# A change to a kernel

A Trainium2 kernel in raw Bass. Each change is traced through the code before it is run; then its result is given, and at the end why.

## The inputs

From the reference program:

~~~python
kernel_name = 'mk_decoder_preln_d4_seqx_r4_610c40'
~~~

The reference program's inputs, by name, type and shape:

~~~text
x: float32 [8, 256, 256]
ctx_1024: float32 [8, 256, 256]
mask_Bx1xSxS2_ik0: int32 [8, 1, 256, 256]
mask_Bx1xS2_ik0: int32 [8, 1, 256]
mask_BxS2_bk1: bool [8, 256]
L0_attn_in_proj_w: float32 [4864, 256]
L0_attn_in_proj_b: float32 [4864]
L0_attn_conv_w: float32 [2304, 4]
L0_attn_dt_bias: float32 [32]
L0_attn_A_log: float32 [32]
L0_attn_L: float32 [32, 15]
L0_attn_D: float32 [32]
L0_attn_norm_w: float32 [2048]
L0_attn_out_proj_w: float32 [256, 2048]
L0_attn_out_proj_b: float32 [256]
L0_xattn_Wq: float32 [256, 256]
L0_xattn_bq: float32 [256]
L0_xattn_Wk: float32 [256, 256]
L0_xattn_bk: float32 [256]
L0_xattn_Wv: float32 [256, 256]
L0_xattn_bv: float32 [256]
L0_xattn_Wo: float32 [256, 256]
L0_xattn_bo: float32 [256]
L0_ffn_gate_w: float32 [8, 256]
L0_ffn_gate_b: float32 [8]
L0_ffn_w1: float32 [8, 256, 256]
L0_ffn_b1: float32 [8, 256]
L0_ffn_w3: float32 [8, 256, 256]
L0_ffn_b3: float32 [8, 256]
L0_ffn_w2: float32 [8, 256, 256]
L0_ffn_b2: float32 [8, 256]
L0_ffn_ws1: float32 [512, 256]
L0_ffn_bs1: float32 [512]
L0_ffn_ws3: float32 [512, 256]
L0_ffn_bs3: float32 [512]
L0_ffn_ws2: float32 [256, 512]
L0_ffn_bs2: float32 [256]
L1_attn_Wq: float32 [256, 256]
L1_attn_Wk: float32 [256, 256]
L1_attn_Wv: float32 [256, 256]
L1_attn_Wo: float32 [256, 256]
L1_attn_bo: float32 [256]
L1_attn_w: float32 [16]
L1_attn_v: float32 [16]
L1_xattn_Wv: float32 [256, 256]
L1_xattn_Wk: float32 [256, 256]
L1_xattn_Wq: float32 [256, 256]
L1_xattn_Wo: float32 [256, 256]
L1_xattn_bo: float32 [256]
L1_ffn_w_gate: float32 [768, 256]
L1_ffn_w_up: float32 [768, 256]
L1_ffn_w_down: float32 [256, 768]
L2_attn_A: float32 [64]
L2_attn_B: float32 [64, 256]
L2_attn_C: float32 [256, 64]
L2_attn_D: float32 [256]
L2_attn_log_dt: float32 [256]
L2_ffn_switch_w: float32 [256, 8]
L2_ffn_switch_b: float32 [8]
L2_ffn_w1: float32 [8, 256, 1024]
L2_ffn_b1: float32 [8, 1024]
L2_ffn_w2: float32 [8, 1024, 256]
L2_ffn_b2: float32 [8, 256]
L3_attn_Wq: float32 [256, 256]
L3_attn_bq: float32 [256]
L3_attn_Wk: float32 [256, 256]
L3_attn_bk: float32 [256]
L3_attn_Wv: float32 [256, 256]
L3_attn_bv: float32 [256]
L3_attn_gamma: float32 [256]
L3_attn_beta: float32 [256]
L3_xattn_Wq: float32 [256, 512]
L3_xattn_Wkv: float32 [256, 1024]
L3_xattn_Wo: float32 [512, 256]
L3_xattn_ln_x_g: float32 [256]
L3_xattn_ln_x_b: float32 [256]
L3_xattn_ln_l_g: float32 [256]
L3_xattn_ln_l_b: float32 [256]
L3_xattn_ln_o_g: float32 [256]
L3_xattn_ln_o_b: float32 [256]
L3_ffn_gate_w: float32 [8, 256]
L3_ffn_we_gate: float32 [8, 256, 256]
L3_ffn_we_up: float32 [8, 256, 256]
L3_ffn_we_down: float32 [8, 256, 256]
L3_ffn_ws_gate: float32 [512, 256]
L3_ffn_ws_up: float32 [512, 256]
L3_ffn_ws_down: float32 [256, 512]
~~~

## The kernel

This version passes the check below. Parts that the changes do not touch are left out, as marked.

~~~python
from contextlib import ExitStack
import math
import numpy as np
import concourse.bass as bass
from concourse import mybir
P = 128
B, T, D = 8, 256, 256
N = B * T
NT = N // P
KD = D // P
TB = T // P
BLK = 512
NBLK = N // BLK
# ... lines 14 to 19 left out
ALU = mybir.AluOpType
AX = mybir.AxisListType
# ... lines 22 to 27 stand in the diff
    def __call__(self, name):
        if name not in self.by_name:
            self.by_name[name] = self.ctx.enter_context(self.nc.semaphore(f"{self.tag}_{name}"))
        return self.by_name[name]
    def clear(self):
        for s in self.by_name.values():
            self.nc.sync.sem_clear(s)
        self.nc.all_engine_barrier()
    def close(self):
        self.ctx.close()
class Ring:
    def __init__(self, sig, name, bufs):
        self.filled, self.emptied, self.bufs = sig(name + "_filled"), sig(name + "_emptied"), bufs
        self.n_in = self.n_out = 0
    def claim(self, eng):
        if self.n_in >= len(self.bufs):
            eng.wait_ge(self.emptied, self.n_in - len(self.bufs) + 1)
        self.n_in += 1
        return self.bufs[(self.n_in - 1) % len(self.bufs)]
    def fill(self, ins):
        ins.then_inc(self.filled, 1)
    def take(self, eng):
        self.n_out += 1
        eng.wait_ge(self.filled, self.n_out)
        return self.bufs[(self.n_out - 1) % len(self.bufs)]
    def empty(self, ins):
        ins.then_inc(self.emptied, 1)
class Chain:
    def __init__(self, eng, sem):
        self.eng, self.sem, self.n = eng, sem, 0
    def link(self, ins):
        self.n += 1
        ins.then_inc(self.sem, 1)
        self.eng.wait_ge(self.sem, self.n)
class Core:
    def __init__(self, nc, ctx, dram):
        self.nc, self.dram = nc, dram
        sb = lambda name, shape, dt=F32: ctx.enter_context(nc.sbuf_tensor(name, shape, dt))
# ... lines 66 to 68 left out
        self.xT = sb("x_feat", [P, KD, N])
        self.ident = sb("ident", [P, P])
        self.scattered = ctx.enter_context(nc.semaphore("rows_scattered"))
        self.returned = [ctx.enter_context(nc.semaphore(f"rows_returned{i}")) for i in range(4)]
        self.n_scattered, self.n_returned = 0, [0] * 4
        self.context_to_turn = False
# ... lines 75 to 80 stand in the diff
    def load(self, tag, pairs):
        nc, sig = self.nc, Signals(self.nc, tag)
        with nc.Block() as block:
            @block.sync
            def _(sp):
                for dst, src in pairs[0::2]:
                    sp.dma_start(dst, src).then_inc(sig("loaded_sp"), 16)
                sp.wait_ge(sig("loaded_sp"), 16 * len(pairs[0::2]))
            @block.scalar
            def _(act):
                for dst, src in pairs[1::2]:
                    act.dma_start(dst, src).then_inc(sig("loaded_act"), 16)
                if len(pairs) > 1:
                    act.wait_ge(sig("loaded_act"), 16 * len(pairs[1::2]))
# ... lines 95 to 98 left out
    sig = Signals(nc, tag)
# ... lines 100 to 102 left out
        def _(pe):
            for n in range(NBLK):
                for k in range(KD):
                    bank = ring.claim(pe)
                    for j in range(4):
                        last = nc.tensor.transpose(bank[:, j * P:(j + 1) * P], src[:, 4 * n + j, k * P:(k + 1) * P], c.ident[:])
                    ring.fill(last)
        @block.scalar
        def _(act):
            for n in range(NBLK):
                for k in range(KD):
                    bank = ring.take(act)
                    ring.empty(nc.scalar.activation(dstT[:, k, n * BLK:(n + 1) * BLK], bank[:], ACT.Copy))
    sig.clear()
    sig.close()
def normalise(c, tag, src, dst=None, dstT=None, gain=None, shift=None, eps=1e-5, loads=(), also=None, twice=False, gain_load=None):
    nc = c.nc
    sig = Signals(nc, tag)
    with ExitStack() as stack:
        sb = c.tiles(stack, tag)
        stats = sb("stats", [P, NT, 6])
        mv = sb("mv", [P, NT, 2])
        rstd = sb("rstd", [P, NT, 3])
        floor = sb("floor", [P, 1])
        var_scale, var_floor = (1.0 + eps, eps * eps) if twice else (1.0, eps)
        xs = None if dst is not None else [sb(f"xs{i}", [P, 4, D]) for i in range(2)]
# ... lines 129 to 131 left out
            def _(sp):
                if gain is not None:
                    sp.dma_start(*gain_load).then_inc(sig("gain"), 16)
                for to, come_from in loads:
                    sp.dma_start(to, come_from).then_inc(sig("loaded"), 16)
                if loads:
                    sp.wait_ge(sig("loaded"), 16 * len(loads))
# ... lines 139 to 180 left out
                def root(n):
                    ts = slice(4 * n, 4 * n + 4)
                    act.wait_ge(sig("mean_var"), n + 1)
                    nc.scalar.activation(rstd[:, ts, 1], mv[:, ts, 1], ACT.Ln, bias=floor[:, 0:1], scale=var_scale).then_inc(sig("log_var"), 1)
                    act.wait_ge(sig("log_var"), n + 1)
                    nc.scalar.activation(rstd[:, ts, 2], rstd[:, ts, 1], ACT.Exp, scale=-0.5).then_inc(sig("rstd"), 1)
# ... lines 187 to 215 left out
def routed(c, tag, top, F, gated, biases, renorm=False, capacity=None, shared=0, context=None):
    nc, w = c.nc, c.dram
    R, M, KINDS, SM = 8, F // P, 1 + gated, shared // P
    S = top * NT + R - 1
# ... lines 220 to 223 left out
    with ExitStack() as stack:
        sb = c.tiles(stack, tag)
        xn = sb("xn", [P, top, NT, W1])
        row_ids, spare_ids = sb("row_ids", [P, top, NT]), sb("spare_ids", [P, S])
        stats, mv, rstd = sb("stats", [P, NT, 6]), sb("mv", [P, NT, 2]), sb("rstd", [P, NT, 3])
# ... lines 229 to 231 left out
        ones = sb("ones", [P, R])
# ... lines 233 to 236 left out
        n_tiles, upto, before = sb("n_tiles", [P, R]), sb("upto", [P, R]), sb("before", [P, R])
# ... lines 238 to 244 left out
        xs = [sb(f"xs{i}", [P, W1]) for i in range(NX)]
# ... lines 246 to 269 left out
        sig = Signals(nc, tag)
# ... lines 271 to 283 left out
        with nc.Block() as block:
# ... lines 285 to 354 left out
                def turn(s):
                    pe.wait_ge(sig(f"xs{s % NX}"), 16 * (s // NX + 1))
                    bank = t_ring.claim(pe)
                    for k in range(KD):
                        last = nc.tensor.transpose(bank[:, k * P:(k + 1) * P], xs[s % NX][:, k * P:(k + 1) * P], c.ident[:])
                    t_ring.fill(last)
# ... lines 361 to 472 left out
                def root(n):
                    act.wait_ge(sig("var_eps"), n + 1)
                    a(rstd[:, 4 * n:4 * n + 4, 1], rstd[:, 4 * n:4 * n + 4, 0], ACT.Sqrt).then_inc(sig("std"), 1)
# ... lines 476 to 607 left out
            def _(dve):
# ... lines 609 to 728 left out
                for s in range(S + 1):
# ... lines 730 to 746 left out
                    if s:
# ... lines 748 to 753 left out
                        if biases:
                            ins = v.tensor_tensor(ys[j % 4][:], bank, down_b(j % NW), ALU.add)
# ... lines 756 to 793 left out
        sb = c.tiles(stack, tag + "_n")
        stats, mv, rstd, floor = sb("stats", [P, NT, 6]), sb("mv", [P, NT, 2]), sb("rstd", [P, NT, 2]), sb("floor", [P, 1])
        xs = [sb(f"xs{i}", [P, 4, D]) for i in range(2)]
        sig = Signals(nc, tag + "_n")
# ... lines 798 to 802 left out
            def _(sp):
                for to, come_from in first:
                    sp.dma_start(to, come_from).then_inc(sig("decay_consts"), 16)
                for to, come_from in pairs:
                    sp.dma_start(to, come_from).then_inc(sig("loaded"), 16)
                sp.wait_ge(sig("loaded"), 16 * len(pairs))
# ... lines 809 to 863 left out
            def _(pe):
                for n in range(NBLK):
                    pe.wait_ge(sig("normed"), n + 1)
                    for k in range(KD):
                        for j in range(4):
                            last = nc.tensor.transpose(c.banks[2 * n + k][:, j * P:(j + 1) * P], xs[n % 2][:, j, k * P:(k + 1) * P], c.ident[:])
                        last.then_inc(sig("transposed"), 1)
# ... lines 871 to 873 left out
                def root(n):
                    ts = slice(4 * n, 4 * n + 4)
                    act.wait_ge(sig("mean_var"), n + 1)
                    a(rstd[:, ts, 0], mv[:, ts, 1], ACT.Ln, bias=floor[:, 0:1]).then_inc(sig("log_var"), 1)
                    act.wait_ge(sig("log_var"), n + 1)
                    a(rstd[:, ts, 1], rstd[:, ts, 0], ACT.Exp, scale=-0.5).then_inc(sig("rstd"), 1)
# ... lines 880 to 914 left out
def softmax_attention(c, tag, H, rows, MQ, KT, DV, kind, scale, norm=None):
# ... lines 916 to 920 left out
    HT = P // DS
# ... lines 922 to 928 left out
    n, S = len(items), len(items[0][1])
    W = sum(nk for _, _, nk in items[0][1])
    PER_ROW = n // G
    LA, NP, NPT, NSB, RLAG = (2, 12, 8, 8, 4) if twins == 2 else (2, 6, 4, 4, 3)
    total, steps = ROWS * n, ROWS * n // G
# ... lines 934 to 941 left out
    turned = [(kind_, 0, i) for kind_, i in in_order if kind_ != "k"]
# ... lines 943 to 947 left out
    with ExitStack() as stack:
        sb = c.tiles(stack, tag)
# ... lines 950 to 959 left out
        bias = [sb(f"bias{i}", [P, TB if kind == "pairs" else 1, NK]) for i in range(2)]
# ... lines 961 to 977 left out
            stats, mv, rstd = sb("stats", [P, TB, 6]), sb("mv", [P, TB, 2]), sb("rstd", [P, TB, 3])
# ... lines 979 to 993 left out
                def _(pool):
                    for v_ in v:
                        nc.gpsimd.memset(v_[:], 0.0)
                    for e in range(twins):
                        for other in range(twins):
                            nc.gpsimd.memset(summing[:, e, other * DV:(other + 1) * DV], 1.0 if other == e else 0.0)
            sig.clear()
            sig.close()
        sig = Signals(nc, tag)
        with nc.Block() as block:
# ... lines 1004 to 1036 left out
                def claim(key):
                    i = turn_index[key]
                    if i >= 2:
                        pe.wait_ge(t_emptied(turned[i - 2]), n_emptied[turned[i - 2]])
                    return t_bank(key)
# ... lines 1042 to 1158 left out
                def take(key):
                    act.wait_ge(t_filled, turn_index[key] + 1)
                    return t_bank(key)
# ... lines 1162 to 1182 left out
                def root(r):
                    if kind == "latent":
                        act.wait_ge(sig("var_eps"), r + 1)
                        nc.scalar.activation(rstd[:, :, 1], rstd[:, :, 0], ACT.Ln).then_inc(sig("log_var"), 1)
                        act.wait_ge(sig("log_var"), r + 1)
                        nc.scalar.activation(rstd[:, :, 2], rstd[:, :, 1], ACT.Exp, scale=-0.5).then_inc(sig("std"), 1)
# ... lines 1189 to 1243 left out
            def _(dve):
# ... lines 1245 to 1252 left out
                        vec.tensor_scalar(b_[:], m_[:], 0.0, -1e20, ALU.is_equal, ALU.mult).then_inc(sig("bias"), 1)
# ... lines 1254 to 1257 left out
                        vec.tensor_scalar(b_[:, :, 0:T], b_[:, :, 0:T], 3e38, None, ALU.mult).then_inc(sig("bias"), 1)
# ... lines 1259 to 1275 left out
                def scale_mask(g):
# ... lines 1277 to 1281 left out
                    if causal:
                        ins = vec.scalar_tensor_tensor(out=s[:], in0=bank[:, 0:W], scalar=1e-18, in1=rhat[:, items[i][0], :],
# ... lines 1284 to 1335 left out
                    vec.tensor_tensor(xr, xr, y[:], ALU.add).then_inc(sig("added"), 1)
# ... lines 1337 to 1389 left out
        sb = c.tiles(stack, "L2x")
        xb, cb, v = ([sb(f"{n}{i}", [P, TB, D]) for i in range(k)] for n, k in (("xb", 3), ("cb", 2), ("v", 3)))
        mask = [sb(f"mask{i}", [P, T], I32) for i in range(2)]
        bias = [sb(f"bias{i}", [P, T]) for i in range(2)]
# ... lines 1394 to 1396 left out
        sig = Signals(nc, "L2x")
# ... lines 1398 to 1406 left out
                def _(sp):
                    for r in range(ROWS):
                        if r >= 2:
                            sp.wait_ge(sig("bias"), r - 1)
                        sp.dma_start(mask[r % 2][:], w["mask_keys"][row_of(r)].to_broadcast([P, T])).then_inc(sig(f"mask{r % 2}"), 16)
# ... lines 1412 to 1471 left out
                        vec.tensor_tensor(xr, xr, y[i % 2][:], ALU.add).then_inc(sig("added"), 1)
# ... lines 1473 to 1478 left out
                            vec.tensor_scalar(bias[r % 2][:], mask[r % 2][:], -16e9, None, ALU.mult).then_inc(sig("bias"), 1)
# ... lines 1480 to 1496 left out
        sb = c.tiles(stack, "L3xn")
# ... lines 1498 to 1501 left out
def layer1_ffn(c):
    nc, w = c.nc, c.dram
    I = 768
    MI = I // P
# ... lines 1506 to 1510 left out
    with ExitStack() as stack:
        sb = c.tiles(stack, "L1f")
# ... lines 1513 to 1524 left out
        def scale_of(ch, vec, t, factor=None):
# ... lines 1526 to 1537 left out
        def clip(ch, vec, a, low=True):
# ... lines 1539 to 1541 left out
        sig = Signals(nc, "L1f")
        with nc.Block() as block:
# ... lines 1544 to 1551 left out
                def turn(n):
                    pe.wait_ge(sig("dequantised"), ORDER.index(n) + 1)
                    for i, o0, o1 in pieces(n):
                        bank = turned.claim(pe)
                        for o in range(o0, o1):
                            last = nc.tensor.transpose(bank[:, (o - o0) * P:(o - o0 + 1) * P], nat[n][:, o, i * P:(i + 1) * P], c.ident[:])
                        turned.fill(last)
# ... lines 1559 to 1635 left out
            def _(pool):
                for i, n in enumerate(("x", "gate", "up", "mix", "out")):
                    pool.wait_ge(sig("maxima"), i + 1)
                    nc.gpsimd.partition_all_reduce(s[n][:, 0:1], s[n][:, 0:1], P, bass.bass_isa.ReduceOp.max).then_inc(sig("reduced"), 1)
            @block.vector
            def _(dve):
# ... lines 1642 to 1701 left out
                vec.tensor_reduce(s["mix"][:, 0:1], mx[:, 0, :], AX.X, ALU.max).then_inc(sig("maxima"), 1)
                dve.wait_ge(sig("reduced"), 3)
                scale_of(ch, vec, s["up"])
                vec.sem_inc(sig("scale_up"), 1)
# ... lines 1706 to 1709 left out
                vec.sem_inc(sig("scale_mix"), 1)
# ... lines 1711 to 1720 left out
                vec.tensor_reduce(s["out"][:, 0:1], mx[:, 1, :], AX.X, ALU.max).then_inc(sig("maxima"), 1)
                dve.wait_ge(sig("reduced"), 5)
                scale_of(ch, vec, s["out"], factor=s["up"][:, 0:1])
                vec.sem_inc(sig("scale_out"), 1)
                def add(q):
                    dve.wait_ge(sig("y"), q + 1)
                    xs = c.x[:, 2 * q:2 * q + 2, :].rearrange("p t d -> p (t d)")
                    vec.scalar_tensor_tensor(out=xs, in0=c.banks[q % 6][:], scalar=s["out"][:, 1:2], in1=xs,
                                             op0=ALU.mult, op1=ALU.add).then_inc(sig("y_added"), 1)
                for q in range(N // OUT):
                    dve.wait_ge(sig("out_rounded"), q + 1)
                    clip(ch, vec, gate[:, :, q * OUT:(q + 1) * OUT])
                    vec.sem_inc(sig("out_q"), 1)
# ... lines 1734 to 1736 left out
                    add(q)
# ... lines 1738 to 1879 stand in the diff
    nc, w = c.nc, c.dram
    H, DH = 16, 16
    SHIFT = 0.21
    with ExitStack() as stack:
        sb = c.tiles(stack, "L3a")
        xn = sb("xn", [P, NT, D])
# ... lines 1886 to 1888 left out
        ones, diag = sb("ones", [P, P]), sb("blockdiag", [P, P])
# ... lines 1890 to 1894 left out
        row = lambda n: w[n].rearrange("(a n) -> a n", a=1)
# ... lines 1896 to 1899 left out
        sig = Signals(nc, "L3a")
        with nc.Block() as block:
            qk_banks, v_bank, sum_bank, turned_bank, kv_bank, out_bank = c.banks[0:2], c.banks[2], c.banks[3], c.banks[4], c.banks[5], c.banks[6]
            @block.tensor
            def _(pe):
                mm = nc.tensor.matmul
                def project(r):
                    x = lambda k, t: c.xT[:, k, r * T + t * P:r * T + (t + 1) * P]
                    for t in range(TB):
# ... lines 1909 to 1912 left out
                        mm(qk_banks[t][:], ones[0:1, :], bqk[0:1, :], start=False, stop=True).then_inc(sig("qk"), 1)
# ... lines 1914 to 1986 left out
            def _(dve):
# ... lines 1988 to 2016 left out
                def residual(r):
                    res, z, stats, mv, rstd = res_r[r % 2], z_r[r % 2], stats_r[r % 2], mv_r[r % 2], rstd_r[r % 2]
# ... lines 2019 to 2031 left out
                def finish(r):
                    res, mv, rstd = res_r[r % 2], mv_r[r % 2], rstd_r[r % 2]
# ... lines 2034 to 2055 left out
def layer0_xattn(c):
    nc, w = c.nc, c.dram
    H, DH, G = 16, 16, 4
    STEPS = H // G
    with ExitStack() as stack:
        sb = c.tiles(stack, "L0x")
# ... lines 2062 to 2065 left out
        ones, twin = sb("ones", [P, P]), sb("twin", [P, 2])
# ... lines 2067 to 2071 left out
        eq, rq, ek, rk = sb("eq", [P, KD, T]), sb("rq", [P, KD, T]), sb("ek", [P, TB, D]), sb("rk", [P, TB, D])
        den = [sb(f"den{i}", [P, KD, T]) for i in range(2)]
# ... lines 2074 to 2085 stand in the diff
                    nc.gpsimd.memset(k2_[:], 0.0)
            @block.vector
            def _(dve):
# ... lines 2089 to 2094 stand in the diff
            with nc.Block() as block:
                s_ring = Ring(sig, "s", c.banks[0:G])
                acc = c.banks[4:6]
                a_ring, d_ring = Ring(sig, "a", [c.banks[6]]), Ring(sig, "d", [c.banks[7]])
# ... lines 2099 to 2107 stand in the diff
                            for kd in range(KD):
                                last = mm(bank[:, m * T:(m + 1) * T], weights[:, kd, m * P:(m + 1) * P], src[r % 2][:, kd, :],
                                          start=(kd == 0), stop=(kd == KD - 1))
                        ring.fill(last)
# ... lines 2112 to 2128 left out
                    def scores(u):
                        r, gi = divmod(u, STEPS)
# ... lines 2131 to 2140 left out
                    def weigh(u):
                        r, gi = divmod(u, STEPS)
# ... lines 2143 to 2146 left out
                        pe.wait_ge(s_ring.emptied, (u + 1) * G)
# ... lines 2148 to 2159 left out
                    for u in range(total + 1):
                        r, gi = divmod(u, STEPS)
# ... lines 2162 to 2173 left out
                        if gi == 2 and r + 1 < ROWS:
                            pe.wait_ge(sig("sliced"), 2 * (r + 2))
                            features(r + 1, a_ring, wq, xb)
# ... lines 2177 to 2182 stand in the diff
                def _(act):
                    a = nc.scalar.activation
                    def cut(r):
                        a(xb[r % 2][:], c.xT[:, :, bass.ts(row_of(r), T)], ACT.Copy).then_inc(sig("sliced"), 1)
                        a(cb[r % 2][:], c.ctxT[:, :, bass.ts(row_of(r), T)], ACT.Copy).then_inc(sig("sliced"), 1)
                    cut(0)
                    cut(1)
                    for r in range(ROWS):
# ... lines 2191 to 2193 left out
                        for m in range(KD):
                            part = bank[:, m * T:(m + 1) * T]
# ... lines 2196 to 2198 left out
                        act.wait_ge(a_ring.emptied, a_ring.n_out)
                        a(eq[:], eq[:], ACT.Exp, scale=-1.0).then_inc(sig("exp_q"), 1)
# ... lines 2201 to 2203 left out
                        for m in range(KD):
                            for e in range(2):
                                last = a(v[r % 2][:, e, m, :], bank[:, m * T:(m + 1) * T], ACT.Identity, bias=bvt[:, e, m:m + 1], scale=twin[:, e:e + 1])
                        a_ring.empty(last)
                        act.wait_ge(a_ring.emptied, a_ring.n_out)
                        act.sem_inc(sig("v"), 1)
                        act.wait_ge(sig("k_min"), r + 1)
# ... lines 2211 to 2216 stand in the diff
                    def keys(r):
                        pool.wait_ge(sig("exp_q"), r + 1)
                        tt(q[r % 2][:], rq[:], eq[:], ALU.add).then_inc(sig("q"), 1)
                        pool.wait_ge(sig("k"), r + 1)
                        for e in range(2):
# ... lines 2222 to 2229 stand in the diff
                    wide = lambda a: a[:].unsqueeze(1).to_broadcast([P, TB, D])
                    by_token = lambda bank: bank[:].rearrange("p (t d) -> p t d", t=TB)
                    flat = lambda a: a[:].rearrange("p t d -> p (t d)")
                    def raw_keys(r):
                        bank = d_ring.take(dve)
                        d_ring.empty(vec.tensor_tensor(rk[:], by_token(bank), wide(bk), ALU.add))
                        dve.wait_ge(d_ring.emptied, d_ring.n_out)
# ... lines 2237 to 2241 left out
                    def divide(r):
                        dve.wait_ge(sig("inverse"), KD * (r + 1))
                        dve.wait_ge(sig("weighted"), STEPS * (r + 1))
                        for t in range(TB):
                            ts = slice(t * P, (t + 1) * P)
                            vec.tensor_tensor(cT[:, :, ts], acc[t][:, 0:D].rearrange("p (m t) -> p m t", m=KD), den[r % 2][:, :, ts],
                                              ALU.mult).then_inc(sig("cT"), 1)
                    def denominators(r):
                        bank, d = d_ring.take(dve), den[r % 2]
                        d_ring.empty(vec.tensor_tensor(d[:], q[r % 2][:], bank[:].rearrange("p (m t) -> p m t", m=KD), ALU.mult))
                        dve.wait_ge(d_ring.emptied, d_ring.n_out)
# ... lines 2253 to 2257 left out
                    def add(r):
                        bank = d_ring.take(dve)
                        if r:
                            dve.wait_ge(sig("added"), r)
                        d_ring.empty(vec.tensor_tensor(y[:], by_token(bank), wide(bo), ALU.add))
                        dve.wait_ge(d_ring.emptied, d_ring.n_out)
                        xr = c.x[:, bass.ts(row_of(r), TB), :]
                        vec.tensor_tensor(xr, xr, y[:], ALU.add).then_inc(sig("added"), 1)
                    def masks(u):
                        if u >= 2:
                            dve.wait_ge(sig("weighted"), u - 1)
# ... lines 2269 to 2274 stand in the diff
                        r, gi = divmod(u, STEPS)
                        if gi == 3 and r + 1 < ROWS:
                            raw_keys(r + 1)
                        masks(u)
                        if gi == 0:
                            if r:
                                divide(r - 1)
# ... lines 2282 to 2287 stand in the diff
                            keys(r + 1)
                    divide(ROWS - 1)
                    add(ROWS - 1)
            sig.clear()
        sig.close()
def layer0_attn(c):
# ... lines 2294 to 2297 left out
    NPX, NPH = MX // 2, H // 2
# ... lines 2299 to 2331 left out
    with ExitStack() as stack:
        sb = c.tiles(stack, "L0a")
# ... lines 2334 to 2342 left out
        ones, tiny = near[:, 1, :], sb("tiny", [P, 1])
        row = lambda n: w[n].rearrange("(a n) -> a n", a=1)
# ... lines 2345 to 2355 left out
        pre, sp = sb("pre", [P, 2, MH, T]), sb("sp", [P, 2, MH, T])
# ... lines 2357 to 2364 left out
        ex = [sb(f"ex{i}", [P, 2, T]) for i in range(3)]
        xs = [sb(f"xs{i}", [P, TB, T]) for i in range(2)]
# ... lines 2367 to 2371 left out
        stats, mv, rstd = sb("stats", [P, NT, 6]), sb("mv", [P, NT, 2]), sb("rstd", [P, NT, 3])
        normed = lambda n, j: xs[j // 2][:, j % 2, :] if n == 3 else (yzT if n == 1 else zT)[:, j, :]
        sig = Signals(nc, "L0a")
# ... lines 2375 to 2418 left out
                def claim(key):
                    i = index[key]
                    if i >= 3:
                        taken(pe, order[i - 3])
                    return bank_of(key)
# ... lines 2424 to 2451 left out
                def turn(rho, p):
                    bank = claim(("XT", rho, p))
                    pe.wait_ge(sig("silu"), chunk(rho, p) + 1)
                    for t in range(TB):
                        for j in range(2):
                            last = tp(bank[:, t * T + j * P:t * T + (j + 1) * P], xf[chunk(rho, p) % 4][:, j, t * P:(t + 1) * P], c.ident[:])
                    last.then_inc(sig("misc"), 1)
# ... lines 2459 to 2562 left out
                def empty(ins, key):
                    ins.then_inc(emptied_by(key), 1)
# ... lines 2565 to 2759 left out
                def empty(ins, key):
                    ins.then_inc(emptied_by(key), 1)
# ... lines 2762 to 2963 left out
def pack(inputs):
    i = {k: np.asarray(v) for k, v in inputs.items()}
    a = {}
    def rows(w):
# ... lines 2968 to 2979 left out
    spread = lambda v: np.broadcast_to(v[:, None, :], (v.shape[0], P, v.shape[1]))
# ... lines 2981 to 2999 left out
def pack_attention(i, a, rows, cols, tr):
# ... lines 3001 to 3017 left out
    a["L3x_ln"] = np.stack([cols(i[f"L3_xattn_ln_{n}"]) for n in ("l_g", "l_b", "x_g", "x_b")], 1)
# ... lines 3019 to 3021 left out
        a[f"L1f_{n}"] = i[f"L1_ffn_w_{n}"].reshape(o // P, P, k).transpose(1, 0, 2)
# ... lines 3023 to 3028 stand in the diff
    a["L3a_bqk"] = np.concatenate([i["L3_attn_bq"], i["L3_attn_bk"]])
    a["L3a_gamma"], a["L3a_beta"] = i["L3_attn_gamma"], i["L3_attn_beta"]
    freq = (1.0 / 10000.0 ** (np.arange(0, D, 2, dtype=np.float32) / D)).astype(np.float32)
    ang = np.arange(T, dtype=np.float32)[:, None] * freq
    paired = lambda e, o: np.stack([e, o], -1).reshape(TB, P, D).transpose(1, 0, 2).astype(np.float32)
# ... lines 3034 to 3056 left out
    for k in range(7):
        for j in range(P >> (k + 1)):
            start, half = j << (k + 1), 1 << k
# ... lines 3060 to 3082 left out
        sig = Signals(nc, "last")
        with nc.Block() as block:
            @block.sync
            def _(sp):
                sp.dma_start(out, c.x[:]).then_inc(sig("stored"), 16)
                sp.wait_ge(sig("stored"), 16)
# ... lines 3089 to 3094 left out
    dram = {k: nc.dram_tensor(f"in_{k}", v.shape, mybir.dt.from_np(v.dtype), kind="ExternalInput").ap()
            for k, v in arrays.items()}
# ... lines 3097 to 3101 left out
~~~

## The check

Each version is built for the chip and then run in the instruction-level simulator with its race detector on. The run must end, and the outputs must be finite and agree with the reference within bounds. A version can fail by a data race, a semaphore race, a deadlock, NaN or inf, wrong values, a read of memory that it has not written, or a refusal by the build. The simulator fills memory that was never written with NaN and refuses most reads of bytes that still belong to an earlier tile. The race detector takes semaphore waits and drains, with what follows from them, as order. Queue order serves between TensorE's matmuls and transposes, except in the row-tile case below; on another engine it does not order a compute instruction's write after an earlier compute instruction's read, whatever the distance. It also counts as data races, when nothing orders them, two engines on one PSUM bank and 32-partition quadrant, reads included; two matmuls from different row tiles of one tiling mode into one bank and quadrant; and two Pool instructions in which different Q7 cores both read or both write the same 16 partitions, the cores being counted from each operand's start partition. A wait on an engine's compute instruction covers its earlier compute instructions. Most reads of SBUF or PSUM bytes last written under another tensor's name are refused, padding included.

## Change 1, to the kernel above

~~~diff
--- before.py
+++ after.py
@@ -22,6 +22,7 @@
 ROWS = 8
 SPARE = (2 * NT + 7) * P
 ROUND = 12582912.0
+TAPS, TAP_GROUPS = 64, 4
 class Signals:
     def __init__(self, nc, tag):
         self.nc, self.tag, self.ctx, self.by_name = nc, tag, ExitStack(), {}
@@ -75,6 +76,7 @@
         self.kv_rows = nc.dram_tensor("context_keys_values", [B, P, 2 * KD * BLK], F32).ap()
         self.xs_rows = nc.dram_tensor("rows_by_expert", [(2 * NT + 7) * P, D + 1], F32).ap()
         self.ys_rows = nc.dram_tensor("rows_by_token", [SPARE + 2 * N, D], F32).ap()
+        self.tap_rows = nc.dram_tensor("conv_taps", [TAP_GROUPS, 3 * TAPS, D // TAP_GROUPS], F32).ap()
         self.banks = [ctx.enter_context(nc.psum_tensor(f"bank{i}", [P, BLK], F32)) for i in range(8)]
     def tiles(self, stack, tag):
         return lambda name, shape, dt=F32: stack.enter_context(self.nc.sbuf_tensor(f"{tag}_{name}", shape, dt))
@@ -1738,142 +1740,117 @@
         sig.clear()
         sig.close()
 def layer2_attn(c):
-    nc, w = c.nc, c.dram
-    L, S = 64, 64
-    HL, HT = L // 2, T // 2
-    START = (L - 1) // 2
-    EDGE = HL // 2
-    C_PE = 9
+    nc = c.nc
+    L, W = TAPS, D // TAP_GROUPS
+    PER_BANK = BLK // NT
+    tiles = c.xT[:].rearrange("p k n -> p (k n)").rearrange("p (t d) -> p t d", d=D)
     with ExitStack() as stack:
         sb = c.tiles(stack, "L2a")
-        taps, hs = sb("taps", [P, KD, L]), sb("hs", [P, KD, HL])
-        half = [sb(f"half{i}", [P, KD, B, HT + 2 * EDGE]) for i in range(3)]
-        h_of = lambda i, k, j: taps[:, k, 2 * j + i:2 * j + i + 1] if i < 2 else hs[:, k, j:j + 1]
-        with ExitStack() as inner:
-            sw = c.tiles(inner, "L2a")
-            cm, bm = sw("cm", [P, KD, S]), sw("bm", [P, KD, S])
-            am, dvec, ldt = sw("am", [P, S]), sw("dvec", [P, KD]), sw("ldt", [P, KD])
-            power, ones = sw("power", [P, L]), sw("ones", [P, P])
-            la = sw("la", [P, L, S])
-            ex = [sw(f"ex{k}", [P, L, S]) for k in range(KD)]
-            normalise(c, "n2a", c.x, dstT=c.xT, loads=[(cm[:], w["L2a_c"]), (bm[:], w["L2a_b"]), (dvec[:], w["L2a_d"]), (ldt[:], w["L2a_ldt"]),
-                              (power[:], w["iota64"]), (ones[:], w["tri_strict_ones"][:, 1, :]), (am[:], w["L2a_a"].rearrange("(a n) -> a n", a=1).to_broadcast([P, S]))])
-            sig = Signals(nc, "L2a_k")
-            with nc.Block() as block:
-                @block.gpsimd
-                def _(pool):
-                    for h in half:
-                        nc.gpsimd.memset(h[:, :, :, 0:EDGE], 0.0)
-                        nc.gpsimd.memset(h[:, :, :, EDGE + HT:], 0.0)
-                @block.tensor
-                def _(pe):
-                    for k in range(KD):
-                        last = nc.tensor.matmul(c.banks[0][:, 0:S], ones[:], cm[:, k, :], start=(k == 0), stop=(k == KD - 1))
-                    last.then_inc(sig("c_sum"), 1)
-                @block.vector
-                def _(dve):
-                    ch = Chain(dve, sig("dve_chain"))
-                    vec = nc.vector
-                    vec.tensor_tensor(la[:], power[:].unsqueeze(2).to_broadcast([P, L, S]),
-                                      am[:].unsqueeze(1).to_broadcast([P, L, S]), ALU.mult).then_inc(sig("exponents"), 1)
-                    dve.wait_ge(sig("c_sum"), 1)
-                    ch.link(vec.tensor_tensor(cm[:], c.banks[0][:, 0:S].unsqueeze(1).to_broadcast([P, KD, S]), bm[:], ALU.mult))
-                    dve.wait_ge(sig("parted"), 2)
-                    vec.tensor_tensor(half[2][:, :, :, EDGE:EDGE + HT], half[0][:, :, :, EDGE:EDGE + HT], half[1][:, :, :, EDGE:EDGE + HT], ALU.add)
-                    for k in range(KD):
-                        dve.wait_ge(sig("powers"), k + 1)
-                        ch.link(vec.tensor_tensor(ex[k][:], ex[k][:], cm[:, k, :].unsqueeze(1).to_broadcast([P, L, S]), ALU.mult))
-                        ch.link(vec.tensor_reduce(taps[:, k, :], ex[k][:], AX.X, ALU.add))
-                    ch.link(vec.tensor_tensor(taps[:, :, START], taps[:, :, START], dvec[:], ALU.add))
-                    by_phase = taps[:].rearrange("p k (j i) -> p k j i", i=2)
-                    vec.tensor_tensor(hs[:], by_phase[:, :, :, 0], by_phase[:, :, :, 1], ALU.add)
-                @block.scalar
-                def _(act):
-                    for i in range(2):
-                        for k in range(KD):
-                            last = nc.scalar.activation(half[i][:, k, :, EDGE:EDGE + HT],
-                                                        c.xT[:, k, :].rearrange("p (b t i) -> p b t i", b=B, i=2)[:, :, :, i], ACT.Copy)
-                        last.then_inc(sig("parted"), 1)
-                    nc.scalar.activation(ldt[:], ldt[:], ACT.Exp).then_inc(sig("dt"), 1)
-                    act.wait_ge(sig("dt"), 1)
-                    act.wait_ge(sig("exponents"), 1)
-                    for k in range(KD):
-                        nc.scalar.activation(ex[k][:], la[:], ACT.Exp, scale=ldt[:, k:k + 1]).then_inc(sig("powers"), 1)
-            sig.clear()
-            sig.close()
-        even = [sb(f"even{k}", [P, B, HT + 1]) for k in range(KD)]
-        both = [sb(f"both{k}", [P, B, HT]) for k in range(KD)]
-        y = [sb(f"y{k}", [P, B, T]) for k in range(KD)]
-        diag = sb("diag", [P, KD, HL + C_PE, P])
-        ON_PE = [(1, j) for j in range(HL)] + [(2, j) for j in range(C_PE)]
+        band = [sb(f"band{g}", [P, L, W]) for g in range(TAP_GROUPS)]
+        moved = sb("moved", [P, B, TB + 1, D])
+        stats, mv, rstd, floor = sb("stats", [P, NT, 6]), sb("mv", [P, NT, 2]), sb("rstd", [P, NT, 2]), sb("floor", [P, 1])
+        xn = [sb(f"xn{i}", [P, 4, D]) for i in range(2)]
+        flip = sb("flip", [P, 2, P])
+        low, high = slice(0, P // 2), slice(P // 2, P)
+        flip_bank = lambda n, kind, i: c.banks[n % 2 * 4 + 2 * kind + i]
+        of_halves = lambda n, i, half: flip_bank(n, 1, i)[half, :].rearrange("p (t d) -> p t d", t=TB)
         sig = Signals(nc, "L2a")
         with nc.Block() as block:
-            moved = lambda i, k, j: half[i][:, k, :, HL - 1 - j:HL - 1 - j + HT + (i == 0)]
-            odd_banks = lambda k: c.banks[4 * k:4 * k + 2]
-            both_banks = lambda k: c.banks[4 * k + 2:4 * k + 4]
+            @block.sync
+            def _(sp):
+                sp.dma_start(flip[:], c.dram["flips"]).then_inc(sig("flip"), 16)
+                rows = c.tap_rows.tensor
+                for g in range(TAP_GROUPS):
+                    sp.dma_start(band[g][:].rearrange("p t d -> p (t d)"),
+                                 bass.AP(rows, g * 3 * L * W, [[W, P], [1, L * W]])).then_inc(sig(f"band{g}"), 16)
+                for g in range(TAP_GROUPS):
+                    sp.wait_ge(sig(f"band{g}"), 16)
+            @block.gpsimd
+            def _(pool):
+                nc.gpsimd.memset(moved[low, :, 0, :], 0.0).then_inc(sig("edges"), 1)
+                nc.gpsimd.memset(moved[high, :, TB, :], 0.0).then_inc(sig("edges"), 1)
+            @block.vector
+            def _(dve):
+                vec = nc.vector
+                ch = Chain(dve, sig("dve_chain"))
+                vec.memset(floor[:], 1e-5).then_inc(sig("floor"), 1)
+                for n in range(NBLK + 1):
+                    if n < NBLK:
+                        for t in range(4 * n, 4 * n + 4):
+                            last = vec.bn_stats(stats[:, t, :], c.x[:, t, :])
+                        ch.link(last)
+                        for t in range(4 * n, 4 * n + 4):
+                            last = vec.bn_aggr(mv[:, t, :], stats[:, t, :])
+                        last.then_inc(sig("mean_var"), 1)
+                    if n:
+                        dve.wait_ge(sig("rstd"), n)
+                        if n >= 3:
+                            dve.wait_ge(sig("flipped"), n - 2)
+                        for t in range(4 * n - 4, 4 * n):
+                            last = vec.tensor_scalar(xn[(n - 1) % 2][:, t % 4, :], c.x[:, t, :], mv[:, t, 0:1], rstd[:, t, 1:2], ALU.subtract, ALU.mult)
+                        last.then_inc(sig("normed"), 1)
+                for n in range(NBLK // 2, NBLK):
+                    dve.wait_ge(sig("flipped"), n + 1)
+                    for i in range(2):
+                        vec.tensor_copy(moved[high, 2 * n + i, 1:TB + 1, :], of_halves(n, i, high)).then_inc(sig("moved"), 1)
+                for q in range(8):
+                    dve.wait_ge(sig("convolved"), q + 1)
+                    xs = c.x[:, :, q * PER_BANK:(q + 1) * PER_BANK]
+                    vec.tensor_tensor(xs, xs, c.banks[q][:].rearrange("p (d t) -> p t d", t=NT), ALU.add)
             @block.scalar
             def _(act):
-                for k in range(KD):
-                    for n, (i, j) in enumerate(ON_PE):
-                        nc.scalar.activation(diag[:, k, n, :], c.ident[:], ACT.Copy, scale=h_of(i, k, j)).then_inc(sig("diagonal"), 1)
+                a = nc.scalar.activation
+                def root(n):
+                    ts = slice(4 * n, 4 * n + 4)
+                    act.wait_ge(sig("mean_var"), n + 1)
+                    a(rstd[:, ts, 0], mv[:, ts, 1], ACT.Ln, bias=floor[:, 0:1]).then_inc(sig("log_var"), 1)
+                    act.wait_ge(sig("log_var"), n + 1)
+                    a(rstd[:, ts, 1], rstd[:, ts, 0], ACT.Exp, scale=-0.5).then_inc(sig("rstd"), 1)
+                def take(n):
+                    act.wait_ge(sig("flipped"), n + 1)
+                    for i in range(2):
+                        b = 2 * n + i
+                        a(tiles[:, TB * b:TB * b + TB, :].rearrange("p t d -> p (t d)"), flip_bank(n, 0, i)[:], ACT.Copy).then_inc(sig("moved"), 1)
+                        a(moved[low, b, 0:TB, :], of_halves(n, i, low), ACT.Copy).then_inc(sig("moved"), 1)
+                        if n < NBLK // 2:
+                            a(moved[high, b, 1:TB + 1, :], of_halves(n, i, high), ACT.Copy).then_inc(sig("moved"), 1)
+                nc.scalar.preload_act_table_set("natural_log_exp_and_others")
+                act.wait_ge(sig("floor"), 1)
+                root(0)
+                root(1)
+                for n in range(NBLK):
+                    if 2 <= n + 1 < NBLK:
+                        root(n + 1)
+                    take(n)
             @block.tensor
             def _(pe):
-                def turn(k):
-                    pe.wait_ge(sig("joined"), k + 1)
-                    for q in range(4):
-                        for a in range(4):
-                            t = 4 * q + a
-                            last = nc.tensor.transpose(c.banks[q][:, a * P:(a + 1) * P], y[k][:, t // TB, t % TB * P:(t % TB + 1) * P], c.ident[:])
-                        last.then_inc(sig("turned"), 1)
-                for k in range(KD):
-                    for n, (i, j) in enumerate(ON_PE):
-                        pe.wait_ge(sig("diagonal"), k * len(ON_PE) + n + 1)
-                        for q in range(2):
-                            last = nc.tensor.matmul((odd_banks(k) if i == 1 else both_banks(k))[q][:], diag[:, k, n, :],
-                                                    moved(i, k, j)[:, q * 4:(q + 1) * 4, :],
-                                                    start=(j == 0), stop=(j == (HL if i == 1 else C_PE) - 1))
-                        if j == (HL if i == 1 else C_PE) - 1:
-                            last.then_inc(sig("on_pe"), 1)
-                        if k == 1 and i == 1 and j == HL // 2:
-                            turn(0)
-                pe.wait_ge(sig("added"), 4)
-                turn(1)
-            @block.vector
-            def _(dve):
-                ch = Chain(dve, sig("dve_chain"))
-                vec = nc.vector
-                def taps_of(k, acc, i, js, less=None):
-                    for n, j in enumerate(js):
-                        if n == 0 and less is None:
-                            ch.link(vec.tensor_scalar(acc, moved(i, k, j), h_of(i, k, j), None, ALU.mult))
-                        else:
-                            ch.link(vec.scalar_tensor_tensor(out=acc, in0=moved(i, k, j), scalar=h_of(i, k, j), in1=less if n == 0 else acc,
-                                                             op0=ALU.mult, op1=ALU.subtract if n == 0 else ALU.add))
-                def join(k):
-                    by_phase = y[k][:].rearrange("p b (t i) -> p b t i", i=2)
-                    flat = lambda bank: bank[:].rearrange("p (b t) -> p b t", b=4)
-                    dve.wait_ge(sig("on_pe"), 2 * k + 2)
-                    for q in range(2):
-                        rows = slice(4 * q, 4 * q + 4)
-                        vec.tensor_tensor(by_phase[:, rows, :, 1], even[k][:, rows, 1:HT + 1], flat(odd_banks(k)[q]), ALU.add)
-                        last = vec.tensor_tensor(both[k][:, rows, :], both[k][:, rows, :], flat(both_banks(k)[q]), ALU.add)
-                    ch.link(last)
-                    for q in range(2):
-                        rows = slice(4 * q, 4 * q + 4)
-                        last = vec.tensor_tensor(by_phase[:, rows, :, 0], both[k][:, rows, :], flat(odd_banks(k)[q]), ALU.subtract)
-                    last.then_inc(sig("joined"), 1)
-                def add(k):
-                    for q in range(4):
-                        dve.wait_ge(sig("turned"), 4 * k + q + 1)
-                        xs = c.x[:, 4 * q:4 * q + 4, k * P:(k + 1) * P]
-                        vec.tensor_tensor(xs, xs, c.banks[q][:].rearrange("p (a d) -> p a d", a=4), ALU.add).then_inc(sig("added"), 1)
-                for k in range(KD):
-                    taps_of(k, even[k][:], 0, range(HL))
-                    taps_of(k, both[k][:], 2, range(C_PE, HL), less=even[k][:, :, 0:HT])
-                    if k == 1:
-                        add(0)
-                    join(k)
-                add(1)
+                pe.wait_ge(sig("flip"), 16)
+                for n in range(NBLK):
+                    pe.wait_ge(sig("normed"), n + 1)
+                    if n >= 2:
+                        pe.wait_ge(sig("moved"), 6 * (n - 1))
+                    for kind in range(2):
+                        for i in range(2):
+                            last = nc.tensor.matmul(flip_bank(n, kind, i)[:], flip[:, kind, :],
+                                                    xn[n % 2][:, 2 * i:2 * i + 2, :].rearrange("p t d -> p (t d)"), start=True, stop=True)
+                    last.then_inc(sig("flipped"), 1)
+                as_it_lies = lambda d: tiles[:, :, d]
+                before = lambda d: moved[:, :, 0:TB, d]
+                behind = lambda d: moved[:, :, 1:TB + 1, d]
+                quarters = [(before, 1), (as_it_lies, 0), (as_it_lies, 1), (behind, 0)]
+                pe.wait_ge(sig("moved"), 6 * NBLK)
+                pe.wait_ge(sig("edges"), 2)
+                for d in range(D):
+                    g, j = divmod(d, W)
+                    if j == 0:
+                        pe.wait_ge(sig(f"band{g}"), 16)
+                    at = d % PER_BANK * NT
+                    for q, (window, half) in enumerate(quarters):
+                        taps = band[g][:, half * L // 2:(half + 1) * L // 2, j]
+                        last = nc.tensor.matmul(c.banks[d // PER_BANK][q * L // 2:(q + 1) * L // 2, at:at + NT], taps, window(d),
+                                                start=True, stop=True)
+                    if d % PER_BANK == PER_BANK - 1:
+                        last.then_inc(sig("convolved"), 1)
         sig.clear()
         sig.close()
 def layer3_attn(c):
@@ -2074,12 +2051,28 @@
         att = [sb(f"att{i}", [P, 3 * P]) for i in range(2 * G)]
         cT, y = sb("cT", [P, KD, T]), sb("y", [P, TB, D])
         row = lambda n: w[n].rearrange("(a n) -> a n", a=1)
+        L, START, CHUNKS, SPAN = TAPS, (TAPS - 1) // 2, 4, TAPS // 4
+        t_cm, t_bm, t_am, t_power = sb("t_cm", [P, KD, L]), sb("t_bm", [P, KD, L]), sb("t_am", [P, L]), sb("t_power", [P, L])
+        t_dvec, t_ldt = sb("t_dvec", [P, KD]), sb("t_ldt", [P, KD])
+        t_la = [sb(f"t_la{i}", [P, SPAN, L]) for i in range(CHUNKS)]
+        t_ex = [sb(f"t_ex{i}", [P, SPAN, L]) for i in range(CHUNKS * KD)]
+        taps, t_rows, t_zeros = sb("taps", [P, KD, L]), sb("t_rows", [L, D]), sb("t_zeros", [L, D])
+        tap_loads = [(t_cm[:], w["L2a_c"]), (t_bm[:], w["L2a_b"]), (t_dvec[:], w["L2a_d"]), (t_ldt[:], w["L2a_ldt"]),
+                     (t_power[:], w["iota64"]), (t_am[:], row("L2a_a").to_broadcast([P, L]))]
         normalise(c, "n0x", c.x, dstT=c.xT, also=(c.ctx, c.ctxT) if c.context_to_turn else None, loads=[(wq[:], w["L0x_wq"]), (wv[:], w["L0x_wv"]), (wk[:], w["L0x_wk"]), (wo[:], w["L0x_wo"]),
                           (bq[:], w["L0x_bq"]), (bv[:], w["L0x_bv"]), (bk[:], row("L0x_bk").to_broadcast([P, D])),
                           (bo[:], row("L0x_bo").to_broadcast([P, D])), (causal[:], w["causal"]), (twin[:], w["twin"]),
-                          (ones[:], w["tri_strict_ones"][:, 1, :])])
+                          (ones[:], w["tri_strict_ones"][:, 1, :])] + tap_loads)
         sig = Signals(nc, "L0x_z")
         with nc.Block() as block:
+            @block.tensor
+            def _(pe):
+                for kd in range(KD):
+                    last = nc.tensor.matmul(c.banks[0][:, 0:L], ones[:], t_cm[:, kd, :], start=(kd == 0), stop=(kd == KD - 1))
+                last.then_inc(sig("c_sum"), 1)
+            @block.scalar
+            def _(act):
+                nc.scalar.activation(t_ldt[:], t_ldt[:], ACT.Exp)
             @block.gpsimd
             def _(pool):
                 for k2_ in k2:
@@ -2089,6 +2082,9 @@
                 nc.vector.tensor_scalar(nbq[:], bq[:], -1.0, None, ALU.mult)
                 for e in range(2):
                     nc.vector.tensor_scalar(bvt[:, e, :], bv[:], twin[:, e:e + 1], None, ALU.mult)
+                dve.wait_ge(sig("c_sum"), 1)
+                nc.vector.tensor_tensor(t_cm[:], c.banks[0][:, 0:L].unsqueeze(1).to_broadcast([P, KD, L]), t_bm[:], ALU.mult)
+        sig.clear()
         sig.close()
         sig = Signals(nc, "L0x")
         with nc.Fori(0, B // ROWS) as turn:
@@ -2099,9 +2095,25 @@
                 row_of = lambda r: turn * ROWS + r
                 total = ROWS * STEPS
                 heads = lambda gi: [8 * (gi // 2) + 2 * d + gi % 2 for d in range(G)]
+                @block.sync
+                def _(sp):
+                    sp.wait_ge(sig("tap_zeros"), 1)
+                    rows = c.tap_rows.rearrange("g k d -> k g d")
+                    spread = lambda a: a.rearrange("k (g d) -> k g d", g=TAP_GROUPS)
+                    sp.dma_start(rows[0:L], spread(t_zeros[:])).then_inc(sig("tap_rows"), 16)
+                    sp.dma_start(rows[2 * L:3 * L], spread(t_zeros[:])).then_inc(sig("tap_rows"), 16)
+                    sp.wait_ge(sig("tap_turned"), 1)
+                    sp.dma_start(rows[L:2 * L], spread(t_rows[:])).then_inc(sig("tap_rows"), 16)
+                    sp.wait_ge(sig("tap_rows"), 48)
                 @block.tensor
                 def _(pe):
                     mm = nc.tensor.matmul
+                    def turn_taps():
+                        pe.wait_ge(sig("taps"), 1)
+                        bank = a_ring.claim(pe)
+                        for kd in range(KD):
+                            last = nc.tensor.transpose(bank[0:L, kd * P:(kd + 1) * P], taps[:, kd, :], c.ident[:])
+                        a_ring.fill(last)
                     def features(r, ring, weights, src):
                         bank = ring.claim(pe)
                         for m in range(KD):
@@ -2177,6 +2189,8 @@
                             tokens(d_ring, wk, cb[(r + 1) % 2])
                         if gi == 3 and r + 1 < ROWS:
                             features(r + 1, a_ring, wv, cb)
+                        if u == total - 3:
+                            turn_taps()
                     pe.wait_ge(sig("cT"), TB * ROWS)
                     tokens(d_ring, wo, cT)
                 @block.scalar
@@ -2211,6 +2225,14 @@
                         a(ek[:], ek[:], ACT.Exp).then_inc(sig("exp_k"), 1)
                         if r + 2 < ROWS:
                             cut(r + 2)
+                        if r < CHUNKS:
+                            act.wait_ge(sig("tap_exponents"), r + 1)
+                            for kd in range(KD):
+                                a(t_ex[KD * r + kd][:], t_la[r][:], ACT.Exp, scale=t_ldt[:, kd:kd + 1]).then_inc(sig("tap_powers"), 1)
+                    bank = a_ring.take(act)
+                    a_ring.empty(a(t_rows[:], bank[0:L, 0:D], ACT.Copy))
+                    act.wait_ge(a_ring.emptied, a_ring.n_out)
+                    act.sem_inc(sig("tap_turned"), 1)
                 @block.gpsimd
                 def _(pool):
                     tt = nc.gpsimd.tensor_tensor
@@ -2222,8 +2244,23 @@
                             own = lambda a: a.rearrange("p t (u e d) -> p t u e d", e=2, d=DH)[:, :, :, e, :]
                             last = nc.gpsimd.tensor_copy(own(k2[r % 2][:, :, e, :]), own(k[r % 2][:]))
                         last.then_inc(sig("k2"), 1)
+                    def tap_exponents(i):
+                        part = t_power[:, i * SPAN:(i + 1) * SPAN]
+                        tt(t_la[i][:], part.unsqueeze(2).to_broadcast([P, SPAN, L]), t_am[:].unsqueeze(1).to_broadcast([P, SPAN, L]),
+                           ALU.mult).then_inc(sig("tap_exponents"), 1)
+                    def tap_products(i):
+                        for kd in range(KD):
+                            n = KD * i + kd
+                            pool.wait_ge(sig("tap_powers"), n + 1)
+                            tt(t_ex[n][:], t_ex[n][:], t_cm[:, kd, :].unsqueeze(1).to_broadcast([P, SPAN, L]),
+                               ALU.mult).then_inc(sig("tap_products"), 1)
+                    nc.gpsimd.memset(t_zeros[:], 0.0).then_inc(sig("tap_zeros"), 1)
                     for r in range(ROWS):
                         keys(r)
+                        if r < CHUNKS:
+                            tap_exponents(r)
+                        if 1 <= r <= CHUNKS:
+                            tap_products(r - 1)
                 @block.vector
                 def _(dve):
                     vec = nc.vector
@@ -2269,6 +2306,14 @@
                         for d in range(G):
                             bank = s_ring.take(dve)
                             s_ring.empty(vec.tensor_tensor(att[(u % 2) * G + d][:], bank[:, 0:3 * P], causal[:], ALU.mult))
+                    def sum_taps(i):
+                        for kd in range(KD):
+                            n = KD * i + kd
+                            dve.wait_ge(sig("tap_products"), n + 1)
+                            vec.tensor_reduce(taps[:, kd, i * SPAN:(i + 1) * SPAN], t_ex[n][:], AX.X, ALU.add).then_inc(sig("tap_sums"), 1)
+                    def add_skip():
+                        dve.wait_ge(sig("tap_sums"), CHUNKS * KD)
+                        vec.tensor_tensor(taps[:, :, START], taps[:, :, START], t_dvec[:], ALU.add).then_inc(sig("taps"), 1)
                     raw_keys(0)
                     keys(0)
                     for u in range(total):
@@ -2282,6 +2327,10 @@
                             denominators(r)
                         if gi in (1, 2):
                             invert(r, gi - 1)
+                        if gi == 1 and 2 <= r <= CHUNKS + 1:
+                            sum_taps(r - 2)
+                        if gi == 1 and r == CHUNKS + 2:
+                            add_skip()
                         if gi == 2 and r:
                             add(r - 1)
                         if gi == 3 and r + 1 < ROWS:
@@ -3023,6 +3072,8 @@
     a["L2a_c"] = i["L2_attn_C"].reshape(KD, P, 64).transpose(1, 0, 2)
     a["L2a_b"] = i["L2_attn_B"].T.reshape(KD, P, 64).transpose(1, 0, 2)
     a["L2a_a"], a["L2a_d"], a["L2a_ldt"] = i["L2_attn_A"], cols(i["L2_attn_D"]), cols(i["L2_attn_log_dt"])
+    anti, half = np.eye(P, dtype=np.float32)[::-1], np.eye(P // 2, dtype=np.float32)[::-1]
+    a["flips"] = np.stack([anti, np.kron(np.eye(2, dtype=np.float32), half)], 1)
     a["iota64"] = np.broadcast_to(np.arange(64, dtype=np.float32), (P, 64))
     a["L3a_wqk"] = rows(np.concatenate([i["L3_attn_Wq"].T, i["L3_attn_Wk"].T], 1))
     a["L3a_wv"], a["L3a_bv"] = rows(i["L3_attn_Wv"].T), i["L3_attn_bv"]
~~~

### Trace

1. The diff, in order.
   - Hunk 1 adds `TAPS, TAP_GROUPS = 64, 4`.
   - Hunk 2 adds the DRAM tensor `conv_taps` [4, 192, 64].
   - Hunk 3 rewrites `layer2_attn`: buffers `band`, `moved` [128, 8, 3, 256], `xn`, `flip`; all eight banks; semaphores `flip`, `band{g}`, `edges`, `normed`, `flipped`, `moved`, `convolved`.
   - Hunk 4 adds the tap tiles, loads and set-up to `layer0_xattn` (`c_sum`, bank 0).
   - Hunks 5 and 6 add the `tap_rows` DMAs and `turn_taps` on `a_ring`.
   - Hunks 7 to 10 add tap exponents, powers, products and sums on ScalarE, Pool and VectorE (`tap_*`, `taps`).
   - Hunk 11 packs `flips`.

2. Set-up in `layer0_xattn`. PE reads `t_cm` into bank 0 and increments `c_sum`. VectorE waits for 1 and then overwrites `t_cm`, so the write follows the read. It takes one PSUM input (bank 0) and one SBUF input, which the Trainium skill's PSUM page allows. ScalarE rewrites `t_ldt` alone. The block ends before the next begins. This closes.

3. The tap pipeline.
   - For r = 0, Pool writes `t_la[0]` and `tap_exponents` becomes 1. ScalarE waits for r+1 = 1, writes `t_ex[0]` and `t_ex[1]`, and `tap_powers` becomes 2.
   - At r = 1 Pool runs `tap_products(0)`, waiting for 1 and 2. At r = 2, gi = 1, VectorE runs `sum_taps(0)`, waiting for 1 and 2.
   - The last trips are `tap_products(3)` at r = 4 (waits 7 and 8) and `sum_taps(3)` at r = 5. `add_skip` at r = 6 waits for 8, and column START = 31 is complete by then.
   - Each `t_la` and `t_ex` tile is separate, so nothing is reused. The counts agree.

4. `turn_taps` runs at u = total−3 = 29, which is r = 7, gi = 1. The last `features` on `a_ring` were issued at r = 6, gi = 3, so the tap turn is the ring's last fill. ScalarE takes it after its row loop, in the same order. `t_rows` is drained by the `emptied` wait before `tap_turned`. The three DMAs write disjoint thirds of `conv_taps`, and 48 counts all of them. This closes, finite and ordered.

5. The band load reads `[[W, P], [1, L * W]]` from g·192·64, so partition p and tap column l see row p+l. The greatest is 127+63 = 190, below 192, so it stays in bounds. Rows 0 to 63 and 128 to 191 hold zeros, and 64 to 127 hold the taps. Thus `band[p, l]` is h[p+l−64].

6. Which window is right? Output m of quarter 0 uses half 1, so its coefficient is h[p+m−32]. With START = 31, y[m] = Σ h[m−s+31]·x[s], so partition p must hold s = 63−p. The block flip gives the low half x[63−p] of its own tile, and the high half x[191−p], which must come from the previous tile. So `before` at t needs low = tile t and high = tile t−1. The copies agree: `moved[low, b, 0:TB, :]` puts tile t in slot t, and `moved[high, b, 1:TB + 1, :]` puts tile t in slot t+1.

7. Which slots do the copies leave? TB = 2. Low partitions get slots 0 and 1, leaving low slot 2. High partitions get slots 1 and 2, leaving high slot 0. The edge zeros are written by `memset(moved[low, :, 0, :], 0.0)` and `memset(moved[high, :, TB, :], 0.0)`: low slot 0 and high slot 2. These are not the slots left over. Both are slots that the copies also write.

8. Does anything order these memsets against the copies? ScalarE's first copy in `take(0)` writes `moved[low, 0, 0:2, :]` after `act.wait_ge(sig("flipped"), 1)`. `flipped` comes from PE, which has by then waited for `flip` and `normed` only. `normed` comes from VectorE, which waited for `rstd`; ScalarE waited for `floor` and `mean_var`. None of these chains contains Pool. `sig("edges")` has one waiter, `pe.wait_ge(sig("edges"), 2)`, placed after all four flips and after `moved` reaches 24. So Pool's write to low partitions, slot 0, and ScalarE's write to the same bytes have no order.

9. The high half is the same. `moved[high, b, 1:TB + 1, :]` on ScalarE for n = 0, 1 and on VectorE for n = 2, 3 writes slot 2, which Pool also zeros. VectorE waits only for `flipped`. In time the memsets would probably come first, but the detector asks for an order by wait, and there is none.

10. What do the matmuls read? `before` reads slots 0 and 1 over all 128 partitions, so high slot 0 is read. `behind` reads slots 1 and 2, so low slot 2 is read. Nobody writes either under the name `moved`. At d = 0 the first quarter would therefore meet unwritten or another tensor's bytes. This is a second certain fault, later in the run than the copies.

11. The `moved` count. For n = 0 and 1, ScalarE gives six each. For n = 2 and 3 it gives four and VectorE two, so the total is 24 = 6·NBLK. Could PE's wait for 12 at n = 3 be met by VectorE's increments for n = 2 while `take(1)` is unfinished? PE first waits for `normed` 4, which needs `root(3)`, issued on ScalarE after `take(1)`. That covers all twelve ScalarE increments. This closes.

12. The `convolved` adds take bank q after PE's 32nd column of that bank, and PE has moved on to bank q+1. Each bank holds 32·16 = 512 columns. The quarters write partitions 32q to 32q+31 with K = 128, a single row tile. This closes.

13. Two faults are certain: the unordered double write of `moved` by Pool against ScalarE and VectorE, and the reads of the two slots that stay unwritten. The double write is met first, at the first `take`, before PE passes its wait for `moved` 24. The forecast is a data race, with an unwritten read as the next candidate.

Verdict before the run: it fails with a data race (chance of passing: 2 in 100).

### Result

The version failed with a data race.

~~~text
RaceCondition: Single-core race (core 0)
WRITE(L2a_moved) without proper synchronization with prior op WRITE(L2a_moved) which is Pool instruction #281, but this WRITE is only synchronized with Pool instructions through #280.
Prior Instruction I-26294 :  PL Memset out=[dt.float32@L2a_moved_set:[[6144, 64], [768, 8], [1, 256]]] mode=Const constant=0  update:S[L2a_edges]++1
Current Instruction I-26393 : ACT Activation out=[dt.float32@L2a_moved_set:[[6144, 64], [1, 512]]] in=[dt.float32@bank2_set:[[512, 64], [1, 512]], 0, 1, 0] func=ActivationFunctionType.Copy  update:S[L2a_moved]++1
~~~

## Trying a fix

Steps 7 and 8 found this: Pool instruction #281, memset I-26294 on `moved`'s low slot 0, has no order against ScalarE's copy I-26393. Step 10's unwritten slots share the cause. Exchanging the halves zeros exactly the uncopied slots; a wait alone would leave NaN there.

~~~diff
--- before.py
+++ after.py
@@ -1768,6 +1768,6 @@
             @block.gpsimd
             def _(pool):
-                nc.gpsimd.memset(moved[low, :, 0, :], 0.0).then_inc(sig("edges"), 1)
-                nc.gpsimd.memset(moved[high, :, TB, :], 0.0).then_inc(sig("edges"), 1)
+                nc.gpsimd.memset(moved[high, :, 0, :], 0.0).then_inc(sig("edges"), 1)
+                nc.gpsimd.memset(moved[low, :, TB, :], 0.0).then_inc(sig("edges"), 1)
             @block.vector
             def _(dve):
~~~

Pool now writes high slot 0 and low slot 2, bytes that no copy touches, and PE's `edges` wait still precedes the reads. `before` meets zeros ahead of the first tile and `behind` meets zeros after the last, as the convolution requires. No count or allocation changes. The remaining risk is a hidden fault in the band layout or the column-tiled matmuls; their printed coefficients and orders agree. Chance of passing: 90 in 100.

The patched version passed the check.

The pass confirms that exchanging the halves clears the race, and PE's reads of both edge slots went through; the patched version was not run on a chip. The patch cures the fault, gives up nothing and leaves no other place to mend. "a wait alone would leave NaN there" is too firm: the slots would stay unwritten, and could hold an earlier tensor's bytes, whose read is refused.

## Why change 1 failed

The message gives the deciding rule: two writes of the same bytes on different engines need an order, by waits or drains that lead from one to the other. Before the change no such wait was needed: Pool zeroed `0:EDGE` and `EDGE + HT:` of `half`, while the copies filled `EDGE:EDGE + HT`, so the bytes were disjoint. A chip would compute with stale bytes on any timing, since this block never writes the two edge slots that are read (not run).

The trace in hindsight. The forecast was right, and by the reported cause. Steps 7 and 8 decided it. The recounts hold: `moved` 24, 32 × 16 = 512 columns per bank, greatest band row 190. Two details of the trace are false, and neither bears on the verdict. Step 1 misnumbers the hunks from the fourth on: the diff has twelve, with the set-up in 4 and 5, the `tap_rows` DMAs and `turn_taps` in 6 and 7, the tap pipeline in 8 to 11 and `flips` in 12. Step 8 calls the copy into `moved[low, 0, 0:2, :]` ScalarE's first in `take(0)`; the first goes to `tiles`, and this one is the second.

The second fault of step 10, reads of two unwritten slots, was never reached in the failing run; the patched version does not have it, since it zeros exactly those slots. The VectorE pair of step 9 was not reported by any run, and the same exchange removes it.

To carry over. When a buffer is filled in parts and its edges are zeroed on another engine, list the slots that each part's copies write. Check that the memsets cover every other slot that is read. Where a memset and a copy write the same bytes, something must order them, and an overlap may be the sign that another slot stays unwritten.
